# A change to a kernel

A Trainium2 kernel in raw Bass. Each change is traced through the code before it is run; then its result is given, and at the end why.

## The inputs

From the reference program:

~~~python
kernel_name = 'mk_adj_preln_d2_adj_r2_2b9f6e'
~~~

The reference program's inputs, by name, type and shape:

~~~text
x: float32 [3327, 256]
adj: float32 [3327, 3327]
L0_gnn_W_sa: float32 [256, 256]
L0_gnn_a_sa: float32 [1, 512]
L0_gnn_W_gcnb: float32 [256, 256]
L0_gnn_b_gcnb: float32 [256]
L0_gnn_Wa: float32 [1, 512]
L0_gnn_ba: float32 [1]
L0_gnn_Wb: float32 [1, 512]
L0_gnn_bb: float32 [1]
L1_gnn_W: float32 [256, 256]
L1_gnn_b: float32 [256]
~~~

## The kernel

This version passes the check below. Parts that the changes do not touch are left out, as marked.

~~~python
from contextlib import ExitStack
import concourse.bass as bass
from concourse import mybir
F32 = mybir.dt.float32
F16 = mybir.dt.float16
BF16 = mybir.dt.bfloat16
U32 = mybir.dt.uint32
ALU = mybir.AluOpType
ACT = mybir.ActivationFunctionType
P = 128
QUAD = 32
LN_EPS = 1e-5
SUM_EPS = 1e-5
SLOPE = 0.01
def gnn_kernel(nc, x, adj, W_sa, a_sa, W_g, b_g, Wa, ba, Wb, bb, W1, b1, out):
    N, D = x.shape
    PAIRS = -(-N // (2 * P))
    TILES = 2 * PAIRS
    QN = TILES * QUAD
    HALVES = D // P
    LAST = PAIRS - 1
    RING = 8
    LAG = 6
    ONE, G0, T0, HIW = D, D + 2, 2 * D + 2, 2 * D + 4
    LOW = 2 * D + 2
    GROUPS = [(0, 2), (2, 4), (4, 8), (8, PAIRS)]
    BATCHES = [(0, 1), (1, 2), (2, 3), (3, 4), (4, 5), (5, 7), (7, 9), (9, PAIRS)]
    CHUNKS = [(0, 6), (6, PAIRS)]
    SPREAD = [(1, 7), (7, PAIRS)]
    NC = len(CHUNKS)
    ORDER = [LAST - 1, LAST] + list(range(LAST - 1))
    def chunk_of(u):
        return [c for c, (a, b) in enumerate(CHUNKS) if a <= u < b][0]
    def batch_of(i):
        return [n for n, (a, b) in enumerate(BATCHES) if a <= i < b][0]
    def group_of(i):
        return [g for g, (a, b) in enumerate(GROUPS) if a <= i < b][0]
    with ExitStack() as ctx:
        def sb(name, shape, dt=F32):
            return ctx.enter_context(nc.sbuf_tensor(name, shape, dt))
        def ps(name, banks=1):
            return ctx.enter_context(nc.psum_tensor(name, [P, banks * 512], F32))
        def sem(name):
            return ctx.enter_context(nc.semaphore(name))
        sl_store = nc.dram_tensor("sl_store", [PAIRS, 2 * P], F32, kind="Internal").ap()
        adjT_store = nc.dram_tensor("adjT_store", [PAIRS, P, PAIRS * 256], U32, kind="Internal").ap()
        xs = sb("xs", [P, TILES, D])
        HI = sb("HI", [P, TILES, HIW], F16)
        LO = sb("LO", [P, TILES, LOW], F16)
        HI1 = sb("HI1", [P, TILES, D], F16)
        LO1 = sb("LO1", [P, TILES, D], F16)
        stage = sb("stage", [P, 2, 4, QN], BF16)
        adjT = [sb(f"adjT{k}", [P, PAIRS, 2, P, 2], BF16) for k in range(2)]
        Z = sb("Z", [P, RING, 2, 2 * P])
        E2 = sb("E2", [P, RING, 2, 2 * P], BF16)
        srw = sb("srw", [P, TILES, 6])
        sr99 = sb("sr99", [P, TILES])
        sr01 = sb("sr01", [P, TILES])
        el = sb("el", [P, TILES])
        bst = sb("bst", [P, 2, 2, 6])
        mv = sb("mv", [P, PAIRS, 2, 2])
        ve = sb("ve", [P, PAIRS, 2])
        rstd = sb("rstd", [P, PAIRS, 2])
        nmr = sb("nmr", [P, PAIRS, 2])
        unused = sb("unused", [P, 1])
        halfs = sb("halfs", [P, PAIRS, 2])
        epss = sb("epss", [P, PAIRS, 2])
        hf = sb("hf", [P, 2, 2, D])
        hTh = sb("hTh", [P, 2, HALVES, 2 * P], F16)
        hTl = sb("hTl", [P, 2, HALVES, 2 * P], F16)
        ident = sb("ident", [P, P])
        w6 = sb("w6", [P, 6, HALVES])
        w6rest = sb("w6rest", [P, 6, HALVES])
        w6s = sb("w6s", [P, HALVES, 18], BF16)
        scored = sb("scored", [P, 2, 6])
        bias6 = sb("bias6", [P, 6])
        wrows = sb("wrows", [8, P])
        ones = sb("ones", [P, P])
        diag = sb("diag", [P, 2, P])
        bgrep = sb("bgrep", [P, D])
        b1rep = sb("b1rep", [P, D])
        wabs = sb("wabs", [P, 4])
        wmax0 = sb("wmax0", [P, 4])
        wmax = sb("wmax", [P, 4])
        winv = sb("winv", [P, 4])
        wh = sb("wh", [P, HALVES, 2 * D], F16)
        wl = sb("wl", [P, HALVES, 2 * D], F16)
        w1h = sb("w1h", [P, HALVES, D], F16)
        w1l = sb("w1l", [P, HALVES, D], F16)
        degs = sb("degs", [P, TILES])
        degm = sb("degm", [P, TILES])
        drp = sb("drp", [P, TILES])
        drw = sb("drw", [P, TILES])
        selfw = sb("selfw", [P, TILES])
        tcol = sb("tcol", [P, 2, 2])
        ssum = sb("ssum", [P, 2])
        rs = sb("rs", [P, 2])
        rsg = sb("rsg", [P, 2])
        zg = sb("zg", [P, 2, 2])
        eg = sb("eg", [P, 2, 2])
        eg1 = sb("eg1", [P, 2, 2])
        gate = sb("gate", [P, 2, 2])
        gscale = sb("gscale", [P, 2, 2])
        ub = sb("ub", [P, 2, D])
        wm = sb("wm", [P, 2, D])
        wx = sb("wx", [P, 2, D])
        late = sb("late", [P, 8, D])
        wsg = [late[:, 0:2], late[:, 2:4]]
        w1 = late[:, 4:6]
        arep = late[:, 6:8].rearrange("p k d -> p (k d)")
        hp = late[:, 0:2]
        hpw = late[:, 2:4]
        osb = [late[:, 4:6], late[:, 6:8]]
        prod = [wm[:, 0], wm[:, 1], wx[:, 0], wx[:, 1]]
        wdiag = ub[:].rearrange("p e d -> p (e d)").bitcast(BF16)[:, 0:4 * P].rearrange("p (k n) -> p k n", k=4)
        ones16 = ones[:].bitcast(BF16).rearrange("p (n w) -> p n w", w=2)[:, :, 1]
        slw = LO1[:].rearrange("p (m e) d -> p m (e d)", e=2).bitcast(F32)
        adj1 = [adjT[1][:], adjT[0][:],
                stage[:].rearrange("p e b q -> p (e b q)").rearrange("p (u e i v) -> p u e i v", u=PAIRS, e=2, v=2)]
        accE = ps("accE", 2)
        accA = [ps("accA0", 2), ps("accA1", 2)]
        tp = ps("tp")
        pw = ps("pw")
        dn = accA[1]
        def bank(t, e):
            return t[:, 512 * e:512 * e + 512]
# ... lines 127 to 154 left out
        hf_ok = sem("hf_ok")
        hT_ps = sem("hT_ps")
        hTh_ok = sem("hTh_ok")
        hTl_ok = sem("hTl_ok")
        proj = sem("proj")
        srw_ok = sem("srw_ok")
# ... lines 161 to 166 left out
        el_ok = sem("el_ok")
        dn_ps = sem("dn_ps")
        hi_ok = sem("hi_ok")
        lo_ok = sem("lo_ok")
# ... lines 171 to 186 left out
        unit_done = sem("unit_done")
        a_done = sem("a_done")
        zg_ok = sem("zg_ok")
        eg_ok = sem("eg_ok")
        gate_c = sem("gate_c")
        gate_ok = sem("gate_ok")
        gscale_ok = sem("gscale_ok")
        ub_ok = sem("ub_ok")
        bg_ok = sem("bg_ok")
        rs_c = sem("rs_c")
        rs_ok = sem("rs_ok")
        rsg_ok = sem("rsg_ok")
        wm_ok = sem("wm_ok")
        wx_ok = sem("wx_ok")
        half_ok = sem("half_ok")
        x1_ok = sem("x1_ok")
        hf1_ok = sem("hf1_ok")
        hT1_ps = sem("hT1_ps")
        hT1h_ok = sem("hT1h_ok")
        hT1l_ok = sem("hT1l_ok")
        dn1_ps = sem("dn1_ps")
        hi1_ok = sem("hi1_ok")
        lo1_ok = sem("lo1_ok")
        adj_ld = [[sem(f"adj_ld{c}_{b}") for b in range(3)] for c in range(NC)]
        part_done = [sem(f"part_done{c}") for c in range(NC)]
        hp_ok = sem("hp_ok")
        hpw_c = sem("hpw_c")
        hpw_ok = sem("hpw_ok")
        bgb_ok = sem("bgb_ok")
        tcol_ok = sem("tcol_ok")
        degm_ok = sem("degm_ok")
        drp_ok = sem("drp_ok")
        drw_ok = sem("drw_ok")
        selfw_ok = sem("selfw_ok")
        tile_done = sem("tile_done")
        y_ok = sem("y_ok")
        o_ok = sem("o_ok")
        o_out = [sem("o_out0"), sem("o_out1")]
        def load_x(engine, g, quadrants=range(4)):
            u0, u1 = GROUPS[g]
            for b in quadrants:
                full = u1 if (b < 3 or u1 < PAIRS) else PAIRS - 1
                src = bass.AP(x.tensor, (QN * b + 64 * u0) * D, [[2 * D, QUAD], [64 * D, full - u0], [1, 2 * D]])
                dst = xs[32 * b:32 * b + 32, 2 * u0:2 * full, :].rearrange("p (u v) d -> p u (v d)", v=2)
# ... lines 231 to 238 left out
        def x_count(g):
            return 16 * (4 if g < len(GROUPS) - 1 else 6)
        def adj_count(m, c):
            return 16 * (4 * (m + 1) if m < LAST else 4 * LAST + 12)
        def out_count(k, b):
            return 16 * sum({LAST: 3, LAST - 2: 2}.get(ORDER[j], 1) for j in range(k + 1) if j % 2 == b)
        block = ctx.enter_context(nc.Block())
        @block.sync
        def _(sp):
            load_x(sp, 0, (0, 1))
            sp.dma_start(wsg[0], W_sa.rearrange("(h p) o -> p h o", p=P)).then_inc(wsg_in, 16)
            for k, w in enumerate((ba, bb)):
                sp.dma_start(bias6[:, 1 + k:2 + k], bass.AP(w.tensor, 0, [[0, P], [1, 1]])).then_inc(bias_in, 16)
            sp.dma_start(w1, W1.rearrange("(h p) o -> p h o", p=P)).then_inc(w1_in, 16)
            sp.wait_ge(wsg_in, 32)
            sp.wait_ge(pads, 2)
            load_x(sp, 1)
            load_x(sp, 2)
            load_x(sp, 3)
            def spread_left(g):
                a, b = SPREAD[g]
                sp.wait_ge(srw_ok, b)
                sp.dma_start(bass.AP(sl_store.tensor, 2 * P * a, [[1, P], [P, 2 * (b - a)]]), srw[:, 2 * a:2 * b, 3],
                             allow_slow_non_contiguous=True).then_inc(sl_out[g], 16)
                sp.wait_ge(sl_out[g], 16)
                sp.dma_start(slw[:, a:b], bass.AP(sl_store.tensor, 2 * P * a, [[0, P], [2 * P, b - a], [1, 2 * P]])
                             ).then_inc(sl_in[g], 16)
            def keep_adj(m):
                sp.wait_ge(tr_ok, NC * (m + 1))
                sp.dma_start(adjT_store[m], adjT[m % 2][:].rearrange("p u e i v -> p (u e i v)").bitcast(U32)
                             ).then_inc(stored[m % 2], 16)
            sp.dma_start(bgrep[:], bass.AP(b_g.tensor, 0, [[0, P], [1, D]])).then_inc(rep_in, 16)
            sp.dma_start(b1rep[:], bass.AP(b1.tensor, 0, [[0, P], [1, D]])).then_inc(rep_in, 16)
            sp.wait_ge(adj_in[1], adj_count(1, 1))
            spread_left(0)
            keep_adj(0)
            spread_left(1)
            for m in range(1, LAST - 1):
                keep_adj(m)
            for b in range(2):
                sp.wait_ge(stored[b], 16 * len(range(b, LAST - 1, 2)))
            sp.wait_ge(tr_ok, NC * PAIRS)
            for k in range(2, PAIRS):
                for c, (u0, u1) in enumerate(CHUNKS):
                    if k >= 3:
                        sp.wait_ge(part_done[c], k - 2)
                    dst = adj1[k % 3][:, u0:u1].rearrange("p u e i v -> p (u e i v)").bitcast(U32)
                    sp.dma_start(dst, adjT_store[ORDER[k], :, 256 * u0:256 * u1]).then_inc(adj_ld[c][k % 3], 16)
        @block.gpsimd
        def _(pool):
            pool.memset(ident[:], 0.0).then_inc(id0, 1)
            pool.memset(ones[:], 1.0).then_inc(consts, 1)
            pool.memset(halfs[:], -0.5).then_inc(consts, 1)
            pool.memset(epss[:], LN_EPS).then_inc(consts, 1)
            pool.memset(HI[:, :, ONE:G0], 1.0).then_inc(consts, 1)
            pool.wait_ge(id0, 1)
            pool.affine_select(out=ident[:], in_=ident[:], compare_op=ALU.not_equal, fill=1.0, base=0,
                               pattern=[[-1, P]], channel_multiplier=1).then_inc(consts, 1)
            def load_adj(m, c):
                u0, u1 = CHUNKS[c]
                if m >= 1:
# ... lines 300 to 303 left out
                for b in range(4):
                    w0, w1_ = 64 * u0, min(64 * u1, QN if b < 3 else QN - 1)
                    base = m * 64 * N + QN * b + w0
                    if m < LAST:
# ... lines 308 to 314 left out
            def inv_stds(n):
                a, b = BATCHES[n]
                pool.wait_ge(stats, b)
                pool.tensor_tensor(ve[:, a:b], mv[:, a:b, :, 1], epss[:, 0:b - a], ALU.add).then_inc(vplus, 1)
                pool.wait_ge(vplus, n + 1)
                pool.tensor_tensor(rstd[:, a:b], ve[:, a:b], halfs[:, 0:b - a], ALU.pow).then_inc(rstd_ok, 1)
            def score_parts(i):
                pool.wait_ge(srw_ok, i + 1)
                tiles = slice(2 * i, 2 * i + 2)
                pool.tensor_scalar(sr99[:, tiles], srw[:, tiles, 0], 1.0 - SLOPE, None, ALU.mult).then_inc(sr99_ok, 1)
                pool.tensor_scalar(sr01[:, tiles], srw[:, tiles, 0], -SLOPE, None, ALU.mult).then_inc(sr99_ok, 1)
            def gate_columns(i):
# ... lines 327 to 335 left out
                pool.tensor_tensor(LO[:, tiles, 2 * D:LOW], tcol[:], HI[:, tiles, T0:HIW],
                                   ALU.subtract).then_inc(tc_ok, 1)
            def score_weight_parts():
                pool.wait_ge(wprep, 2 * HALVES)
                pool.wait_ge(w6_ok, 2)
                part = [w6s[:, :, 6 * j:6 * j + 6].rearrange("p h k -> p k h") for j in range(3)]
                pool.tensor_copy(part[0], w6[:]).then_inc(w6s_ok, 1)
                pool.wait_ge(w6s_ok, 1)
                pool.tensor_tensor(w6rest[:], w6[:], part[0], ALU.subtract).then_inc(w6r_ok, 1)
                pool.wait_ge(w6r_ok, 1)
                pool.tensor_copy(part[1], w6rest[:]).then_inc(w6s_ok, 1)
                pool.wait_ge(w6s_ok, 2)
                pool.tensor_tensor(part[2], w6rest[:], part[1], ALU.subtract).then_inc(w6s_ok, 1)
            pool.wait_ge(consts, 5)
            inv_stds(0)
# ... lines 351 to 366 left out
            def with_bias(m):
                pool.wait_ge(gate_ok, m + 1)
                if m == 0:
                    pool.wait_ge(rep_in, 32)
                else:
                    pool.wait_ge(wx_ok, m)
                for e in range(2):
# ... lines 374 to 378 left out
            def residual(m):
                pool.wait_ge(wx_ok, m + 1)
                pool.tensor_scalar(wx[:], wx[:], 0.5, 0.5, ALU.mult, ALU.add).then_inc(half_ok, 1)
                pool.wait_ge(half_ok, m + 1)
                tiles = slice(2 * m, 2 * m + 2)
                pool.tensor_tensor(xs[:, tiles], xs[:, tiles], wx[:], ALU.add).then_inc(x1_ok, 1)
            def inv_std1(m):
                pool.wait_ge(stats1, m + 1)
                pool.tensor_tensor(ve[:, m], mv[:, m, :, 1], epss[:, 0], ALU.add).then_inc(vplus1, 1)
                pool.wait_ge(vplus1, m + 1)
                pool.tensor_tensor(rstd[:, m], ve[:, m], halfs[:, 0], ALU.pow).then_inc(rstd1_ok, 1)
# ... lines 390 to 421 left out
        def _(act):
# ... lines 423 to 429 left out
            def norm(i):
                act.wait_ge(x_in[group_of(i)], x_count(group_of(i)))
                act.wait_ge(nmr_ok, batch_of(i) + 1)
                if i >= 2:
                    act.wait_ge(hT_ps, i - 1)
                for e in range(2):
                    act.activation(hf[:, i % 2, e], xs[:, 2 * i + e], ACT.Relu, bias=nmr[:, i, e:e + 1],
                                   scale=rstd[:, i, e:e + 1]).then_inc(hf_ok, 1)
            def turned(i):
                act.wait_ge(hT_ps, i + 1)
                if i >= 2:
                    act.wait_ge(dn_ps, 2 * i - 2)
                act.activation(hTh[:, i % 2].rearrange("p h n -> p (h n)"), tp[:], ACT.Copy).then_inc(hTh_ok, 1)
            def first_weights(k):
                act.wait_ge(winv_ok, 1 if k < 2 else 2)
                src = wsg[k] if k < 2 else w1
                dst = wh[:, :, k * D:(k + 1) * D] if k < 2 else w1h[:]
                act.activation(dst, src, ACT.Copy, scale=winv[:, (0, 1, 3)[k]:(0, 1, 3)[k] + 1]).then_inc(whi_ok, 1)
            def first_halves(i):
                src = dn[:].rearrange("p (e k d) -> p e k d", e=2, k=2)
                for e in range(2):
                    act.wait_ge(dn_ps, 2 * i + e + 1)
                    dst = bass.AP(HI[:].tensor, (2 * i + e) * HIW, [[TILES * HIW, P], [G0, 2], [1, D]])
                    act.activation(dst, src[:, e], ACT.Copy).then_inc(hi_ok, 1)
            def left_first():
                act.wait_ge(wide, 1)
                act.activation(slw[:, 0], bank(accE, 1)[:, 0:2 * P], ACT.Copy).then_inc(left_ok, 1)
            def leaky(m, u):
                n = m * PAIRS + u
                if n == 0:
                    act.wait_ge(left_ok, 1)
                if u == 0 and m in [a for a, _ in SPREAD]:
                    act.wait_ge(sl_in[[a for a, _ in SPREAD].index(m)], 16)
                if m == 0:
# ... lines 464 to 471 left out
            def expo(m, u):
                n = m * PAIRS + u
                act.wait_ge(pl_ok, n + 1)
                for v in range(2):
                    t = 2 * u + v
                    ins = act.activation(Z[:, n % RING, v], Z[:, n % RING, v], ACT.Exp, bias=sr01[:, t:t + 1],
                                         scale=-1.0)
                ins.then_inc(exp_ok, 1)
            def gate_exp(m):
                act.wait_ge(zg_ok, m + 1)
                act.activation(eg[:], zg[:], ACT.Exp, scale=-1.0).then_inc(eg_ok, 1)
            def gated_b(m):
                act.wait_ge(gscale_ok, m + 1)
                if m >= 1:
                    act.wait_ge(bg_ok, m)
                act.activation(degs[:, 2 * m:2 * m + 2], accA[m % 2][:].rearrange("p (e n) -> p e n", e=2)[:, :, 0],
                               ACT.Copy)
                for e in range(2):
                    act.activation(ub[:, e], bank(accA[m % 2], e)[:, 2:D + 2], ACT.Copy,
                                   scale=gscale[:, e, 1:2]).then_inc(ub_ok, 1)
            def half_tanh(m):
                act.wait_ge(wm_ok, 2 * m + 2)
                if m >= 1:
                    act.wait_ge(x1_ok, m)
                act.activation(wx[:], wm[:], ACT.Tanh, scale=0.5).then_inc(wx_ok, 1)
            def norm1(m):
                act.wait_ge(x1_ok, m + 1)
                act.wait_ge(nmr1_ok, m + 1)
                act.wait_ge(hT1_ps, m) if m else act.wait_ge(hT_ps, PAIRS)
                for e in range(2):
                    act.activation(hf[:, 0, e], xs[:, 2 * m + e], ACT.Relu, bias=nmr[:, m, e:e + 1],
                                   scale=rstd[:, m, e:e + 1]).then_inc(hf1_ok, 1)
            def turned1(m):
                act.wait_ge(hT1_ps, m + 1)
                act.wait_ge(dn1_ps, m) if m else act.wait_ge(dn_ps, 2 * PAIRS)
                act.activation(hTh[:, 0].rearrange("p h n -> p (h n)"), tp[:], ACT.Copy).then_inc(hT1h_ok, 1)
            def first_halves1(m):
                act.wait_ge(dn1_ps, m + 1)
                act.activation(HI1[:, 2 * m:2 * m + 2, :], pw[:].rearrange("p (e d) -> p e d", e=2),
                               ACT.Copy).then_inc(hi1_ok, 1)
            norm(0)
            turned(0)
            first_weights(0)
            first_weights(1)
            norm(1)
            for s in range(PAIRS + 5):
                if s == 0:
                    first_halves(0)
                if s + 1 < PAIRS:
                    turned(s + 1)
                if s + 2 < PAIRS:
                    norm(s + 2)
                if 0 <= s - 4 < PAIRS:
                    expo(0, s - 4)
                if 0 < s < PAIRS:
                    first_halves(s)
                if s == 1:
                    left_first()
                if 0 <= s - 3 < PAIRS:
                    leaky(0, s - 3)
                if s == 9:
                    first_weights(2)
            act.wait_ge(srw_ok, PAIRS)
            act.activation(el[:], srw[:, :, 3], ACT.Exp, scale=SLOPE).then_inc(el_ok, 1)
            gate_exp(0)
            gated_b(0)
            for m in range(1, PAIRS):
                for u in range(PAIRS + 1):
                    if u == 1 and m >= 2:
                        norm1(m - 2)
                    if u == 6 and m >= 3:
                        first_halves1(m - 3)
                    if u == 7:
                        half_tanh(m - 1)
                    if u == 9:
                        gate_exp(m)
                        if m >= 2:
                            turned1(m - 2)
                    if u == 12:
                        gated_b(m)
                    if u < PAIRS:
                        leaky(m, u)
                    if u >= 1:
                        expo(m, u - 1)
            norm1(LAST - 1)
            first_halves1(LAST - 2)
            half_tanh(LAST)
            turned1(LAST - 1)
            first_halves1(LAST - 1)
            norm1(LAST)
            turned1(LAST)
            first_halves1(LAST)
            def store_out(k):
                m = ORDER[k]
                if k == LAST:
                    for e in range(2):
                        act.wait_ge(o_ok, k + 1 + e)
                        dst = bass.AP(out.tensor, (m * 64 + e) * D, [[QN * D, 4], [2 * D, QUAD], [1, D]])
                        act.dma_start(dst, osb[k % 2][:, e]).then_inc(o_out[k % 2], 16)
                    return
                act.wait_ge(o_ok, k + 1)
                if m < LAST:
                    dst = bass.AP(out.tensor, m * (64 * D), [[QN * D, 4], [2 * D, QUAD], [1, 2 * D]])
                    act.dma_start(dst, osb[k % 2].rearrange("p e d -> p (e d)")).then_inc(o_out[k % 2], 16)
                    return
                dst = bass.AP(out.tensor, m * (64 * D), [[QN * D, 3], [2 * D, QUAD], [1, 2 * D]])
                act.dma_start(dst, osb[k % 2][0:96].rearrange("p e d -> p (e d)")).then_inc(o_out[k % 2], 16)
                dst = bass.AP(out.tensor, (3 * QN + 64 * m) * D, [[2 * D, QUAD - 1], [1, 2 * D]])
                act.dma_start(dst, osb[k % 2][96:P - 1].rearrange("p e d -> p (e d)")).then_inc(o_out[k % 2], 16)
                dst = bass.AP(out.tensor, (N - 1) * D, [[D, 1], [1, D]])
                act.dma_start(dst, osb[k % 2][P - 1:P, 0]).then_inc(o_out[k % 2], 16)
# ... lines 583 to 587 left out
        def _(pe):
            def transposes(dst, src):
                for h in range(HALVES):
                    for e in range(2):
                        ins = pe.transpose(dst[:, (2 * h + e) * P:(2 * h + e + 1) * P],
                                           src[:, e, h * P:(h + 1) * P], ident[:])
                return ins
            def turn(i):
                pe.wait_ge(hf_ok, 2 * i + 2)
                if i >= 1:
                    pe.wait_ge(hTl_ok, i)
                transposes(tp, hf[:, i % 2]).then_inc(hT_ps, 1)
            def keep_busy(n):
                for _ in range(n):
                    pe.matmul(accA[0][:, 0:2 * P], ones[:].bitcast(BF16)[:, 0:P], ones[:].bitcast(BF16), start=True,
                              stop=True)
            def turn_weights():
                pe.wait_ge(wrows_in, 32)
                pe.transpose(pw[:, 0:8], wrows[:], ident[0:8, 0:8]).then_inc(wturn, 1)
            def project(i):
                if i == 0:
                    pe.wait_ge(w6s_ok, 3)
                pe.wait_ge(hTl_ok, i + 1)
                if i >= 1:
                    pe.wait_ge(srw_ok, i)
                for e in range(2):
                    for h in range(HALVES):
                        rows = slice(e * P, (e + 1) * P)
                        pe.matmul(pw[:, 18 * e:18 * e + 18], hTh[:, i % 2, h, rows], w6s[:, h], start=(h == 0),
                                  stop=False)
                        ins = pe.matmul(pw[:, 18 * e:18 * e + 12], hTl[:, i % 2, h, rows], w6s[:, h, 0:12],
                                        start=False, stop=(h == HALVES - 1))
                ins.then_inc(proj, 1)
            def widen_first():
                pe.wait_ge(diag_ok, 1)
                pe.matmul(bank(accE, 1)[:, 0:2 * P], ones[:], diag[:].rearrange("p e n -> p (e n)"), start=True,
                          stop=True).then_inc(wide, 1)
            def dense(i):
                if i == 0:
                    pe.wait_ge(wlo_ok, 2)
                pe.wait_ge(hTl_ok, i + 1)
                for e in range(2):
                    if i >= 1:
                        pe.wait_ge(lo_ok, 2 * i - 1 + e)
                    rows = slice(e * P, (e + 1) * P)
                    for h in range(HALVES):
                        pe.matmul(bank(dn, e), hTh[:, i % 2, h, rows], wh[:, h], start=(h == 0), stop=False)
                        pe.matmul(bank(dn, e), hTh[:, i % 2, h, rows], wl[:, h], start=False, stop=False)
                        ins = pe.matmul(bank(dn, e), hTl[:, i % 2, h, rows], wh[:, h], start=False,
                                        stop=(h == HALVES - 1))
                    ins.then_inc(dn_ps, 1)
            def spread_weights(k0, k1, n):
                pe.wait_ge(wdiag_ok, n)
                pe.matmul(accE[:, 0:(k1 - k0) * P], ones16, wdiag[:, k0:k1].rearrange("p k n -> p (k n)"),
                          start=True, stop=True).then_inc(wspread, 1)
            def neighbours(m, u):
                if u in [a for a, _ in CHUNKS]:
                    pe.wait_ge(tr_ok, NC * m + chunk_of(u) + 1)
                if u == 0 and m >= 2:
                    pe.wait_ge(ub_ok, 2 * (m - 1))
                if u == 0 and m == 1:
                    pe.wait_ge(lo_ok, 2 * PAIRS)
                if m == 0:
                    pe.wait_ge(lo_ok, 2 * u + 2)
                    pe.wait_ge(tc_ok, u + 1)
                for v in range(2):
                    t = 2 * u + v
                    for e in range(2):
                        w = adjT[m % 2][:, u, e, :, v]
                        dst = bank(accA[m % 2], e)
                        pe.matmul(dst[:, 0:D + 4], w, HI[:, t, ONE:HIW], start=(t == 0), stop=False)
                        ins = pe.matmul(dst[:, 2:D + 4], w, LO[:, t, D:LOW], start=False, stop=(t == TILES - 1))
                if u == LAST:
                    ins.then_inc(a_done, 1)
            def unit(m, u):
                n = m * PAIRS + u
                pe.wait_ge(e2_ok, n + 1)
                if n == 0:
                    pe.wait_ge(wmax_c, 3)
                    pe.wait_ge(left_ok, 1)
                if u == 0 and m >= 1:
                    pe.wait_ge(wm_ok, 2 * m)
                if m == 0:
                    pe.wait_ge(lo_ok, 2 * u + 2)
                for v in range(2):
                    t = 2 * u + v
                    for e in range(2):
                        zhi = Z[:, n % RING, v, e * P:(e + 1) * P].bitcast(BF16).rearrange(
                            "p (i w) -> p i w", w=2)[:, :, 1]
                        zlo = E2[:, n % RING, v, e * P:(e + 1) * P]
                        dst = bank(accE, e)
                        pe.matmul(dst[:, 0:D + 1], zhi, HI[:, t, 0:D + 1], start=(t == 0), stop=False)
                        pe.matmul(dst[:, 0:D], zhi, LO[:, t, 0:D], start=False, stop=False)
                        ins = pe.matmul(dst[:, 0:D + 1], zlo, HI[:, t, 0:D + 1], start=False,
                                        stop=(t == TILES - 1))
                ins.then_inc(unit_done, 1)
            def turn1(m):
                pe.wait_ge(hf1_ok, 2 * m + 2)
                pe.wait_ge(hT1l_ok, m) if m else pe.wait_ge(hTl_ok, PAIRS)
                transposes(tp, hf[:, 0]).then_inc(hT1_ps, 1)
            def dense1(m):
                if m == 0:
                    pe.wait_ge(wlo_ok, 3)
                    pe.wait_ge(srw_ok, PAIRS)
                else:
                    pe.wait_ge(lo1_ok, m)
                pe.wait_ge(hT1l_ok, m + 1)
                for e in range(2):
                    rows = slice(e * P, (e + 1) * P)
                    dst = pw[:, e * D:(e + 1) * D]
                    for h in range(HALVES):
                        pe.matmul(dst, hTh[:, 0, h, rows], w1h[:, h], start=(h == 0), stop=False)
                        pe.matmul(dst, hTh[:, 0, h, rows], w1l[:, h], start=False, stop=False)
                        ins = pe.matmul(dst, hTl[:, 0, h, rows], w1h[:, h], start=False, stop=(h == HALVES - 1))
                ins.then_inc(dn1_ps, 1)
            SETS = [accA[1], accA[0], accE]
            def pooled(k, u):
                m = ORDER[k]
                if u == 0:
                    if k == 0:
                        pe.wait_ge(ub_ok, 2 * LAST)
                    elif k == 1:
                        pe.wait_ge(ub_ok, 2 * PAIRS)
                    elif k == 2:
                        pe.wait_ge(wm_ok, 2 * PAIRS)
                    else:
                        pe.wait_ge(y_ok, 2 * (k - 2))
                if k >= 2 and u in [a for a, _ in CHUNKS]:
                    pe.wait_ge(adj_ld[chunk_of(u)][k % 3], 16 * ((k - 2) // 3 + 1))
                if k < 3:
                    pe.wait_ge(lo1_ok, u + 1)
                for v in range(2):
                    t = 2 * u + v
                    for e in range(2):
                        w = adj1[k % 3][:, u, e, :, v]
                        dst = bank(SETS[k % 3], e)[:, 0:D]
                        pe.matmul(dst, w, HI1[:, t, :], start=(t == 0), stop=False)
                        ins = pe.matmul(dst, w, LO1[:, t, :], start=False, stop=(t == TILES - 1))
                if u + 1 in [b for _, b in CHUNKS]:
                    ins.then_inc(part_done[chunk_of(u)], 1)
            def pooled_tile(k, e):
                if e == 0:
                    pe.wait_ge(y_ok, 2 * (k - 2))
                for u in range(PAIRS):
                    if e == 0 and u in [a for a, _ in CHUNKS]:
                        pe.wait_ge(adj_ld[chunk_of(u)][k % 3], 16 * ((k - 2) // 3 + 1))
                    for v in range(2):
# ... lines 735 to 764 left out
                if s + 1 < PAIRS:
                    project(s + 1)
            for u in range(PAIRS - 4, PAIRS):
                neighbours(0, u)
                unit(0, u - 1)
            unit(0, LAST)
            for u in range(PAIRS):
                neighbours(1, u)
            for m in range(1, LAST):
                for u in range(PAIRS):
                    unit(m, u)
                    if u >= LAG:
                        neighbours(m + 1, u - LAG)
                    if m >= 2 and u == 11:
                        dense1(m - 2)
                for u in range(PAIRS - LAG, PAIRS):
                    neighbours(m + 1, u)
                turn1(m - 1)
            for u in range(PAIRS):
                unit(LAST, u)
                if u >= 4:
                    pooled(0, u - 4)
                if u == 11:
                    dense1(LAST - 2)
            pooled(0, 9)
            turn1(LAST - 1)
            for u in range(4):
                pooled(1, u)
            dense1(LAST - 1)
            for u in range(4, 10):
                pooled(1, u)
            for u in range(2):
                pooled(2, u)
            turn1(LAST)
            for u in range(2, 5):
                pooled(2, u)
            dense1(LAST)
            for u in range(5, 8):
                pooled(2, u)
            for k in range(2):
                for u in range(10, PAIRS):
                    pooled(k, u)
            for u in range(8, PAIRS):
                pooled(2, u)
            for k in range(3, LAST):
                for u in range(PAIRS):
                    pooled(k, u)
            for e in range(2):
                pooled_tile(LAST, e)
        @block.vector
        def _(dve):
# ... lines 816 to 830 left out
            def minus_mean(n):
                a, b = BATCHES[n]
                dve.wait_ge(rstd_ok, n + 1)
                dve.scalar_tensor_tensor(out=nmr[:, a:b], in0=mv[:, a:b, :, 0], scalar=-1.0, in1=rstd[:, a:b],
                                         op0=ALU.mult, op1=ALU.mult).then_inc(nmr_ok, 1)
            def score_weights():
                dve.wait_ge(wsg_in, 32)
                dve.wait_ge(arep_in, 16)
                for h in range(HALVES):
                    for k, dst in enumerate((w6[:, 3, h:h + 1], w6[:, 0, h:h + 1])):
                        dve.tensor_tensor_reduce(out=prod[2 * h + k], in0=wsg[0][:, h, :],
                                                 in1=arep[:, k * D:(k + 1) * D], scale=1.0, scalar=0.0, op0=ALU.mult,
                                                 op1=ALU.add, accum_out=dst).then_inc(wprep, 1)
            def largest(k0, k1):
                for k in range(k0, k1):
                    src = [wsg[0].rearrange("p h d -> p (h d)"), wsg[1].rearrange("p h d -> p (h d)"),
                           w6[:, 4:6, :].rearrange("p k h -> p (k h)"), w1.rearrange("p h d -> p (h d)")][k]
                    dve.tensor_reduce(out=wabs[:, k:k + 1], in_=src, axis=mybir.AxisListType.X, op=ALU.max,
                                      apply_absolute_value=True).then_inc(wabs_ok, 1)
            def on_diagonal(k0, k1):
                dve.wait_ge(wabs_ok, k1)
                for k in range(k0, k1):
                    ins = dve.tensor_scalar(wdiag[:, k], ident[:], wabs[:, k:k + 1], None, ALU.mult)
                ins.then_inc(wdiag_ok, 1)
            def scales(k0, k1, done):
                dve.wait_ge(wspread, done)
                dve.tensor_reduce(out=wmax0[:, k0:k1],
                                  in_=accE[:, 0:(k1 - k0) * P].rearrange("p (k n) -> p k n", k=k1 - k0),
                                  axis=mybir.AxisListType.X, op=ALU.max).then_inc(wmax_c, 1)
                dve.wait_ge(wmax_c, 2 * done - 1)
                dve.tensor_scalar(wmax[:, k0:k1], wmax0[:, k0:k1], 1e-30, None, ALU.max).then_inc(wmax_c, 1)
                dve.wait_ge(wmax_c, 2 * done)
                dve.reciprocal(winv[:, k0:k1], wmax[:, k0:k1]).then_inc(winv_ok, 1)
            def second_weights(k):
                dve.wait_ge(whi_ok, k + 1)
                dve.wait_ge(winv_ok, 1 if k < 2 else 2)
                src = wsg[k] if k < 2 else w1
                hi = wh[:, :, k * D:(k + 1) * D] if k < 2 else w1h[:]
                lo = wl[:, :, k * D:(k + 1) * D] if k < 2 else w1l[:]
                col = (0, 1, 3)[k]
                dve.scalar_tensor_tensor(out=lo, in0=src, scalar=winv[:, col:col + 1], in1=hi, op0=ALU.mult,
                                         op1=ALU.subtract).then_inc(wlo_ok, 1)
            def turned_second(i):
                dve.wait_ge(hTh_ok, i + 1)
                dve.tensor_tensor(hTl[:, i % 2].rearrange("p h n -> p (h n)"), tp[:],
                                  hTh[:, i % 2].rearrange("p h n -> p (h n)"), ALU.subtract).then_inc(hTl_ok, 1)
            def take_scores(i):
                dve.wait_ge(proj, i + 1)
# ... lines 879 to 886 left out
            def diagonal_first():
                dve.wait_ge(srw_ok, 1)
                for e in range(2):
                    ins = dve.tensor_scalar(diag[:, e], ident[:], srw[:, e, 3:4], None, ALU.mult)
                ins.then_inc(diag_ok, 1)
            def second_halves(i):
                for e in range(2):
                    dve.wait_ge(hi_ok, 2 * i + e + 1)
                    first = bass.AP(HI[:].tensor, (2 * i + e) * HIW, [[TILES * HIW, P], [G0, 2], [1, D]])
                    dve.tensor_tensor(LO[:, 2 * i + e, 0:2 * D].rearrange("p (k d) -> p k d", k=2),
                                      bank(dn, e).rearrange("p (k d) -> p k d", k=2), first,
                                      ALU.subtract).then_inc(lo_ok, 1)
            def turn_adj(m, c):
                u0, u1 = CHUNKS[c]
                dve.wait_ge(adj_in[c], adj_count(m, c))
                if m >= 2:
                    if m == 2:
                        dve.wait_ge(unit_done, u1)
                    else:
                        dve.wait_ge(a_done, m - 1)
                    dve.wait_ge(mask_ok, (m - 2) * PAIRS + u1)
                    dve.wait_ge(stored[m % 2], 16 * (m // 2))
                for e in range(2):
                    src = stage[:, e].bitcast(U32).rearrange("p b (u r) -> p b u r", r=QUAD)[:, :, u0:u1]
                    dst = adjT[m % 2][:, u0:u1, e].rearrange("p u (b c) v -> p b u (c v)", b=4).bitcast(U32)
                    ins = dve.transpose(dst, src)
                ins.then_inc(tr_ok, 1)
            def mask(m, u):
                n = m * PAIRS + u
                dve.wait_ge(exp_ok, n + 1)
                dve.wait_ge(tr_ok, NC * m + chunk_of(u) + 1)
                rows = adjT[m % 2][:, u].rearrange("p e i v -> p v (e i)")
                dve.tensor_tensor(Z[:, n % RING], rows, Z[:, n % RING], ALU.mult).then_inc(mask_ok, 1)
            def split(m, u):
                n = m * PAIRS + u
                dve.wait_ge(mask_ok, n + 1)
                hi = Z[:, n % RING].bitcast(BF16).rearrange("p v (i w) -> p v i w", w=2)[:, :, :, 1]
                dve.tensor_tensor(E2[:, n % RING], Z[:, n % RING], hi, ALU.subtract).then_inc(e2_ok, 1)
            def gate_args(m):
                dve.wait_ge(a_done, m + 1)
                for e in range(2):
                    ins = dve.scalar_tensor_tensor(out=zg[:, e], in0=bank(accA[m % 2], e)[:, D + 2:D + 4],
                                                   scalar=wmax[:, 2:3], in1=srw[:, 2 * m + e, 1:3], op0=ALU.mult,
                                                   op1=ALU.add)
                ins.then_inc(zg_ok, 1)
            def gates(m):
                dve.wait_ge(eg_ok, m + 1)
                dve.tensor_scalar(eg1[:], eg[:], 1.0, None, ALU.add).then_inc(gate_c, 1)
                dve.wait_ge(gate_c, m + 1)
                if m >= 1:
                    dve.wait_ge(ub_ok, 2 * m)
                    dve.wait_ge(bg_ok, m)
                dve.reciprocal(gate[:], eg1[:]).then_inc(gate_ok, 1)
                dve.wait_ge(gate_ok, m + 1)
                dve.tensor_tensor(gscale[:], gate[:], bass.AP(wmax[:].tensor, 0, [[4, P], [0, 2], [1, 2]]),
                                  ALU.mult).then_inc(gscale_ok, 1)
            def row_sums(m):
                if m == 0:
                    dve.wait_ge(el_ok, 1)
                dve.wait_ge(unit_done, (m + 1) * PAIRS)
                for e in range(2):
                    ins = dve.scalar_tensor_tensor(out=ssum[:, e:e + 1], in0=el[:, 2 * m + e:2 * m + e + 1],
                                                   scalar=SUM_EPS, in1=bank(accE, e)[:, D:D + 1], op0=ALU.mult,
                                                   op1=ALU.add)
                ins.then_inc(rs_c, 1)
                dve.wait_ge(rs_c, m + 1)
                dve.reciprocal(rs[:], ssum[:]).then_inc(rs_ok, 1)
                dve.wait_ge(rs_ok, m + 1)
                dve.tensor_tensor(rsg[:], rs[:], gscale[:, :, 0], ALU.mult).then_inc(rsg_ok, 1)
                dve.wait_ge(rsg_ok, m + 1)
                dve.wait_ge(bg_ok, m + 1)
                for e in range(2):
                    dve.scalar_tensor_tensor(out=wm[:, e], in0=bank(accE, e)[:, 0:D], scalar=rsg[:, e:e + 1],
                                             in1=wm[:, e], op0=ALU.mult, op1=ALU.add).then_inc(wm_ok, 1)
            def row_stats1(m):
                dve.wait_ge(x1_ok, m + 1)
                for e in range(2):
                    ins = dve.bn_stats(bst[:, 0, e], xs[:, 2 * m + e])
                ins.then_inc(bnr1, 1)
                dve.wait_ge(bnr1, m + 1)
                for e in range(2):
                    ins = dve.bn_aggr(mv[:, m, e], bst[:, 0, e])
                ins.then_inc(stats1, 1)
            def minus_mean1(m):
                dve.wait_ge(rstd1_ok, m + 1)
                dve.scalar_tensor_tensor(out=nmr[:, m], in0=mv[:, m, :, 0], scalar=-1.0, in1=rstd[:, m],
                                         op0=ALU.mult, op1=ALU.mult).then_inc(nmr1_ok, 1)
            def turned_second1(m):
                dve.wait_ge(hT1h_ok, m + 1)
                dve.tensor_tensor(hTl[:, 0].rearrange("p h n -> p (h n)"), tp[:],
                                  hTh[:, 0].rearrange("p h n -> p (h n)"), ALU.subtract).then_inc(hT1l_ok, 1)
            def second_halves1(m):
                dve.wait_ge(hi1_ok, m + 1)
                dve.tensor_tensor(LO1[:, 2 * m:2 * m + 2, :], pw[:].rearrange("p (e d) -> p e d", e=2),
                                  HI1[:, 2 * m:2 * m + 2, :], ALU.subtract).then_inc(lo1_ok, 1)
            def gate_weights():
                dve.wait_ge(wturn, 1)
                rows = pw[:, 0:8].rearrange("p (k r) -> p k r", k=2)
                dve.tensor_copy(w6[:, 4:6, :], rows[:, :, 0:2]).then_inc(w6_ok, 1)
                dve.tensor_copy(w6[:, 1:3, :], rows[:, :, 2:4]).then_inc(w6_ok, 1)
                dve.wait_ge(w6_ok, 2)
            row_stats(0)
            row_stats(1)
            dve.wait_ge(wsg_in, 32)
            largest(0, 1)
            minus_mean(0)
            largest(1, 2)
            on_diagonal(0, 2)
# ... lines 995 to 1028 left out
                    minus_mean(5)
                if s == 10:
                    second_weights(2)
                if s in turns:
                    turn_adj(*turns[s])
                if 0 <= s - 4 < PAIRS:
                    mask(0, s - 4)
                    split(0, s - 4)
            turn_adj(2, 0)
            gate_args(0)
            gates(0)
            for m in range(1, PAIRS):
                for u in range(PAIRS):
                    if u == 4:
                        row_sums(m - 1)
                        if m == 1:
                            turn_adj(2, 1)
                    if u == 6:
                        gate_args(m)
                    if u == 7 and m >= 3:
                        second_halves1(m - 3)
                    if u == 8 and m + 2 < PAIRS:
                        turn_adj(m + 2, 0)
                    if u == 9:
                        gates(m)
                    if u == 10:
                        row_stats1(m - 1)
                        if m >= 2:
                            turned_second1(m - 2)
                    if u == 12:
                        minus_mean1(m - 1)
                    mask(m, u)
                    split(m, u)
                if m + 2 < PAIRS:
                    turn_adj(m + 2, 1)
            row_sums(LAST)
            second_halves1(LAST - 2)
            turned_second1(LAST - 1)
            row_stats1(LAST)
            second_halves1(LAST - 1)
            minus_mean1(LAST)
            turned_second1(LAST)
            second_halves1(LAST)
            def degrees():
                dve.wait_ge(ub_ok, 2 * PAIRS)
                dve.tensor_scalar(degm[:], degs[:], 1.0, None, ALU.max).then_inc(degm_ok, 1)
                dve.wait_ge(degm_ok, 1)
                dve.reciprocal(drp[:], degm[:]).then_inc(drp_ok, 1)
                dve.wait_ge(drp_ok, 1)
                dve.tensor_scalar(drw[:], drp[:], wmax[:, 3:4], None, ALU.mult).then_inc(drw_ok, 1)
                dve.tensor_scalar(selfw[:], drp[:], 1.0, wmax[:, 3:4], ALU.add, ALU.mult).then_inc(selfw_ok, 1)
                dve.wait_ge(drw_ok, 1)
            def pooled_out(k, e):
                t = 2 * ORDER[k] + e
                dve.scalar_tensor_tensor(out=[wx, wm][k % 2][:, e], in0=bank([accA[1], accA[0], accE][k % 3], e)[:, 0:D],
                                         scalar=drw[:, t:t + 1], in1=hpw[:, e], op0=ALU.mult,
                                         op1=ALU.add).then_inc(y_ok, 1)
            def output(k):
                m = ORDER[k]
# ... lines 1088 to 1113 left out
_INS = ['x', 'adj', 'L0_gnn_W_sa', 'L0_gnn_a_sa', 'L0_gnn_W_gcnb', 'L0_gnn_b_gcnb', 'L0_gnn_Wa', 'L0_gnn_ba',
        'L0_gnn_Wb', 'L0_gnn_bb', 'L1_gnn_W', 'L1_gnn_b']
def kernel(**inputs):
# ... lines 1117 to 1122 left out
    for name in _INS:
        a = _np.ascontiguousarray(inputs[name])
        arrays[f"in_{name}_dram"] = a
        args.append(nc.dram_tensor(f"in_{name}_dram", a.shape, _mybir.dt.from_np(a.dtype), kind="ExternalInput").ap())
    shape = inputs['x'].shape
    args.append(nc.dram_tensor("out_0_dram", shape, _mybir.dt.float32, kind="ExternalOutput").ap())
# ... lines 1129 to 1132 left out
~~~

## The check

Each version is built for the chip and then run in the instruction-level simulator with its race detector on. The run must end, and the outputs must be finite and agree with the reference within bounds. A version can fail by a data race, a semaphore race, a deadlock, NaN or inf, wrong values, a read of memory that it has not written, or a refusal by the build. The simulator fills memory that was never written with NaN and refuses most reads of bytes that still belong to an earlier tile. The race detector takes semaphore waits and drains, with what follows from them, as order. Queue order serves between TensorE's matmuls and transposes, except in the row-tile case below; on another engine it does not order a compute instruction's write after an earlier compute instruction's read, whatever the distance. It also counts as data races, when nothing orders them, two engines on one PSUM bank and 32-partition quadrant, reads included; two matmuls from different row tiles of one tiling mode into one bank and quadrant; and two Pool instructions in which different Q7 cores both read or both write the same 16 partitions, the cores being counted from each operand's start partition. A wait on an engine's compute instruction covers its earlier compute instructions. Most reads of SBUF or PSUM bytes last written under another tensor's name are refused, padding included.

## Change 1, to the kernel above

~~~diff
--- before.py
+++ after.py
@@ -66,8 +66,8 @@
         halfs = sb("halfs", [P, PAIRS, 2])
         epss = sb("epss", [P, PAIRS, 2])
         hf = sb("hf", [P, 2, 2, D])
-        hTh = sb("hTh", [P, 2, HALVES, 2 * P], F16)
-        hTl = sb("hTl", [P, 2, HALVES, 2 * P], F16)
+        hTx = sb("hTx", [P, 2, 2, HALVES, 2 * P], F16)
+        hfx = sb("hfx", [P, 2, HALVES, 2, P], F16)
         ident = sb("ident", [P, P])
         w6 = sb("w6", [P, 6, HALVES])
         w6rest = sb("w6rest", [P, 6, HALVES])
@@ -105,6 +105,7 @@
         wm = sb("wm", [P, 2, D])
         wx = sb("wx", [P, 2, D])
         late = sb("late", [P, 8, D])
+        hTh, hTl = hTx[:, :, 0], hTx[:, :, 1]
         wsg = [late[:, 0:2], late[:, 2:4]]
         w1 = late[:, 4:6]
         arep = late[:, 6:8].rearrange("p k d -> p (k d)")
@@ -201,9 +202,9 @@
         half_ok = sem("half_ok")
         x1_ok = sem("x1_ok")
         hf1_ok = sem("hf1_ok")
-        hT1_ps = sem("hT1_ps")
-        hT1h_ok = sem("hT1h_ok")
-        hT1l_ok = sem("hT1l_ok")
+        hf1h_ok = sem("hf1h_ok")
+        hf1l_ok = sem("hf1l_ok")
+        hT1_in = sem("hT1_in")
         dn1_ps = sem("dn1_ps")
         hi1_ok = sem("hi1_ok")
         lo1_ok = sem("lo1_ok")
@@ -273,12 +274,24 @@
             spread_left(0)
             keep_adj(0)
             spread_left(1)
+            def turn_rows1(m):
+                sp.wait_ge(hf1l_ok, m + 1)
+                if m >= 1:
+                    sp.wait_ge(dn1_ps, m)
+                sp.dma_start_transpose(hTx[:, 0].rearrange("p a h (e i) -> p (a h e) i", e=2),
+                                       hfx[:].rearrange("p a h e d -> p (a h e d)")).then_inc(hT1_in, 16)
             for m in range(1, LAST - 1):
                 keep_adj(m)
+                if m >= 2:
+                    turn_rows1(m - 2)
+            for m in range(LAST - 1, LAST + 1):
+                turn_rows1(m - 2)
             for b in range(2):
                 sp.wait_ge(stored[b], 16 * len(range(b, LAST - 1, 2)))
             sp.wait_ge(tr_ok, NC * PAIRS)
             for k in range(2, PAIRS):
+                if k in (3, 4):
+                    turn_rows1(LAST - 4 + k)
                 for c, (u0, u1) in enumerate(CHUNKS):
                     if k >= 3:
                         sp.wait_ge(part_done[c], k - 2)
@@ -497,14 +510,16 @@
             def norm1(m):
                 act.wait_ge(x1_ok, m + 1)
                 act.wait_ge(nmr1_ok, m + 1)
-                act.wait_ge(hT1_ps, m) if m else act.wait_ge(hT_ps, PAIRS)
+                act.wait_ge(hf1l_ok, m) if m else act.wait_ge(hT_ps, PAIRS)
                 for e in range(2):
                     act.activation(hf[:, 0, e], xs[:, 2 * m + e], ACT.Relu, bias=nmr[:, m, e:e + 1],
                                    scale=rstd[:, m, e:e + 1]).then_inc(hf1_ok, 1)
-            def turned1(m):
-                act.wait_ge(hT1_ps, m + 1)
-                act.wait_ge(dn1_ps, m) if m else act.wait_ge(dn_ps, 2 * PAIRS)
-                act.activation(hTh[:, 0].rearrange("p h n -> p (h n)"), tp[:], ACT.Copy).then_inc(hT1h_ok, 1)
+            def rounded1(m):
+                act.wait_ge(hf1_ok, 2 * m + 2)
+                if m >= 1:
+                    act.wait_ge(hT1_in, 16 * m)
+                act.activation(hfx[:, 0].rearrange("p h e d -> p e h d"),
+                               hf[:, 0].rearrange("p e (h d) -> p e h d", h=HALVES), ACT.Copy).then_inc(hf1h_ok, 1)
             def first_halves1(m):
                 act.wait_ge(dn1_ps, m + 1)
                 act.activation(HI1[:, 2 * m:2 * m + 2, :], pw[:].rearrange("p (e d) -> p e d", e=2),
@@ -539,14 +554,14 @@
                 for u in range(PAIRS + 1):
                     if u == 1 and m >= 2:
                         norm1(m - 2)
+                    if u == 2 and m >= 2:
+                        rounded1(m - 2)
                     if u == 6 and m >= 3:
                         first_halves1(m - 3)
                     if u == 7:
                         half_tanh(m - 1)
                     if u == 9:
                         gate_exp(m)
-                        if m >= 2:
-                            turned1(m - 2)
                     if u == 12:
                         gated_b(m)
                     if u < PAIRS:
@@ -554,12 +569,12 @@
                     if u >= 1:
                         expo(m, u - 1)
             norm1(LAST - 1)
+            rounded1(LAST - 1)
             first_halves1(LAST - 2)
             half_tanh(LAST)
-            turned1(LAST - 1)
             first_halves1(LAST - 1)
             norm1(LAST)
-            turned1(LAST)
+            rounded1(LAST)
             first_halves1(LAST)
             def store_out(k):
                 m = ORDER[k]
@@ -681,17 +696,13 @@
                         ins = pe.matmul(dst[:, 0:D + 1], zlo, HI[:, t, 0:D + 1], start=False,
                                         stop=(t == TILES - 1))
                 ins.then_inc(unit_done, 1)
-            def turn1(m):
-                pe.wait_ge(hf1_ok, 2 * m + 2)
-                pe.wait_ge(hT1l_ok, m) if m else pe.wait_ge(hTl_ok, PAIRS)
-                transposes(tp, hf[:, 0]).then_inc(hT1_ps, 1)
             def dense1(m):
                 if m == 0:
                     pe.wait_ge(wlo_ok, 3)
                     pe.wait_ge(srw_ok, PAIRS)
                 else:
                     pe.wait_ge(lo1_ok, m)
-                pe.wait_ge(hT1l_ok, m + 1)
+                pe.wait_ge(hT1_in, 16 * (m + 1))
                 for e in range(2):
                     rows = slice(e * P, (e + 1) * P)
                     dst = pw[:, e * D:(e + 1) * D]
@@ -779,7 +790,6 @@
                         dense1(m - 2)
                 for u in range(PAIRS - LAG, PAIRS):
                     neighbours(m + 1, u)
-                turn1(m - 1)
             for u in range(PAIRS):
                 unit(LAST, u)
                 if u >= 4:
@@ -787,7 +797,6 @@
                 if u == 11:
                     dense1(LAST - 2)
             pooled(0, 9)
-            turn1(LAST - 1)
             for u in range(4):
                 pooled(1, u)
             dense1(LAST - 1)
@@ -795,7 +804,6 @@
                 pooled(1, u)
             for u in range(2):
                 pooled(2, u)
-            turn1(LAST)
             for u in range(2, 5):
                 pooled(2, u)
             dense1(LAST)
@@ -971,10 +979,11 @@
                 dve.wait_ge(rstd1_ok, m + 1)
                 dve.scalar_tensor_tensor(out=nmr[:, m], in0=mv[:, m, :, 0], scalar=-1.0, in1=rstd[:, m],
                                          op0=ALU.mult, op1=ALU.mult).then_inc(nmr1_ok, 1)
-            def turned_second1(m):
-                dve.wait_ge(hT1h_ok, m + 1)
-                dve.tensor_tensor(hTl[:, 0].rearrange("p h n -> p (h n)"), tp[:],
-                                  hTh[:, 0].rearrange("p h n -> p (h n)"), ALU.subtract).then_inc(hT1l_ok, 1)
+            def rounded_second1(m):
+                dve.wait_ge(hf1h_ok, m + 1)
+                dve.tensor_tensor(hfx[:, 1].rearrange("p h e d -> p e h d"),
+                                  hf[:, 0].rearrange("p e (h d) -> p e h d", h=HALVES),
+                                  hfx[:, 0].rearrange("p h e d -> p e h d"), ALU.subtract).then_inc(hf1l_ok, 1)
             def second_halves1(m):
                 dve.wait_ge(hi1_ok, m + 1)
                 dve.tensor_tensor(LO1[:, 2 * m:2 * m + 2, :], pw[:].rearrange("p (e d) -> p e d", e=2),
@@ -1043,6 +1052,8 @@
                         row_sums(m - 1)
                         if m == 1:
                             turn_adj(2, 1)
+                    if u == 5 and m >= 2:
+                        rounded_second1(m - 2)
                     if u == 6:
                         gate_args(m)
                     if u == 7 and m >= 3:
@@ -1053,8 +1064,6 @@
                         gates(m)
                     if u == 10:
                         row_stats1(m - 1)
-                        if m >= 2:
-                            turned_second1(m - 2)
                     if u == 12:
                         minus_mean1(m - 1)
                     mask(m, u)
@@ -1062,12 +1071,12 @@
                 if m + 2 < PAIRS:
                     turn_adj(m + 2, 1)
             row_sums(LAST)
+            rounded_second1(LAST - 1)
             second_halves1(LAST - 2)
-            turned_second1(LAST - 1)
             row_stats1(LAST)
             second_halves1(LAST - 1)
             minus_mean1(LAST)
-            turned_second1(LAST)
+            rounded_second1(LAST)
             second_halves1(LAST)
             def degrees():
                 dve.wait_ge(ub_ok, 2 * PAIRS)
~~~

### Trace

**Step 1. The diff, in order.**
- Buffers: `hTh` and `hTl` become views of `hTx` [P,2,2,HALVES,2P] F16. `hfx` [P,2,HALVES,2,P] F16 is new.
- Semaphores: `hT1_ps`, `hT1h_ok`, `hT1l_ok` go; `hf1h_ok`, `hf1l_ok`, `hT1_in` come.
- SP: `turn_rows1(m)` transposes `hfx` into `hTx[:, 0]` by DMA. It is called inside the `keep_adj` loop, twice after it, and at `k in (3, 4)` of the adjacency reload loop.
- ACT: `norm1` waits on `hf1l_ok`. `turned1` becomes `rounded1`, moved to u == 2 and to the tail.
- PE: `turn1` and its three calls go. `dense1` waits `hT1_in` 16(m+1).
- DVE: `turned_second1` becomes `rounded_second1`, at u == 5 and in the tail.

**Step 2. Shape constants.** `tp` has 512 columns and takes HALVES·2·P, so HALVES = 2 and D = 256. The u == 12 branch of the DVE loop must run to give `nmr1_ok`, so PAIRS ≥ 13. At 14 the PAIRS-sized tensors (11288 B per pair) would pass the space limit in step 3. So PAIRS = 13, LAST = 12, TILES = 26, QN = 832.

**Step 3. Does SBUF still fit?** Per partition:
- `xs` 26624, `HI` 26832, `LO` 26728, `HI1` and `LO1` 26624, `stage` 13312, `adjT` 26624: 146744.
- `Z` 16384, `E2` 8192, `hf` 4096, `hTx` 4096, `late` 8192, `ub`/`wm`/`wx` 6144, `wh`/`wl` 4096, `w1h`/`w1l` 2048, `ident`/`ones`/`diag` 2048, `bgrep`/`b1rep` 2048, `wrows` 512: 57856.
- Small tensors 2708.

That gives 207308, and `hfx` adds 2048: 209356. The Trainium skill's SBUF page gives 224 − 16, about 208 KiB. By these sums about 3,500 bytes remain.

**Step 4. Is the transpose legal and the mapping right?** The source is [128, 1024] F16, 2 bytes, in SBUF. The destination is SBUF, [128, 8, 128], with blocks in order (a h e). Source columns are (a h e d), so block j of the source, turned, should hold d on partitions and i on columns. `dense1` reads `hTh[:, 0, h, e*P:(e+1)*P]`, which is that block. The skill's DMA page allows a transpose from SP with a 2-byte dtype and partitions a multiple of 16. How the builder treats a three-dimensional destination is not settled by printed lines. Only one queue transposes, so the two-stream hazard does not arise.

**Step 5. Who writes `hfx` and `hf`, and who might overwrite them early?** `rounded1` waits `hf1_ok` 2m+2, then `hT1_in` 16m before rewriting `hfx[:, 0]`. `rounded_second1` waits `hf1h_ok` m+1, which follows that DMA completion, so `hfx[:, 1]` is free too. `norm1(m)` waits `hf1l_ok` m, which follows both readers of `hf[:, 0]`. For m = 0, `hT_ps` 13 covers PE's old reads. Each access has a semaphore edge.

**Step 6. Is `hTx[:, 0]` free for the DMA?** For m ≥ 1, `dn1_ps` m covers `dense1(m-1)`. For m = 0, `hf1l_ok` 1 descends from `x1_ok`, `wm_ok` and then `unit_done` 13, which comes after PE's layer-0 reads. That descent also covers the ACT and DVE writes those matmuls waited for.

**Step 7. Middle trip, m = 5.** SP runs `keep_adj(5)`, needing `tr_ok` 12, given by `turn_adj(5, 1)` at the end of DVE trip 3. `turn_rows1(3)` needs `hf1l_ok` 4 (DVE trip 5, u = 5) and `dn1_ps` 3 (`dense1(2)`, PE trip 4). `dense1(3)`, PE trip 5 at u = 11, needs `hT1_in` 64, which this gives. `rounded1(3)` needs `hT1_in` 48, from `turn_rows1(2)`. DVE's `turn_adj(7, 0)` at u = 8 needs `stored[1]` 48, from `keep_adj(5)`, already issued ahead of `turn_rows1(3)`. No cycle in the steady state.

**Step 8. After the keep loop.** `range(1, 11)` ends with `keep_adj(10)` and `turn_rows1(8)`. The next loop gives `turn_rows1(9)` and `turn_rows1(10)`. The latter needs `hf1l_ok` 11 (DVE trip 12, u = 5) and `dn1_ps` 10 (`dense1(9)`, PE trip 11). Both are reachable. The k = 2 loads follow without a `part_done` wait.

**Step 9. k = 3 on SP.** `turn_rows1(LAST - 4 + 3)` is `turn_rows1(11)`. It needs `hf1l_ok` 12 and `dn1_ps` 11, the latter from `dense1(10)` at `unit(LAST, 11)`. It completes, and `hT1_in` reaches 192. The loads then wait `sp.wait_ge(part_done[c], k - 2)`: `part_done[0]` ≥ 1, then `part_done[1]` ≥ 1.

**Step 10. Where does PE raise these?** `part_done[0]` rises at `pooled(0, 5)`, inside the LAST unit loop. `part_done[1]` rises only when u + 1 = 13, at `pooled(0, 12)`. PE's tail order is: `pooled(0, 9)`, `pooled(1, 0..3)`, `dense1(11)`, `pooled(1, 4..9)`, `pooled(2, 0..1)`, `pooled(2, 2..4)`, `dense1(LAST)`, `pooled(2, 5..7)`, and only then `for k in range(2): for u in range(10, PAIRS)`. So `pooled(0, 12)` lies behind `dense1(12)`.

**Step 11. Can `dense1(12)` pass?** It does `pe.wait_ge(hT1_in, 16 * (m + 1))` = 208. Thirteen transposes are needed, and the thirteenth is `turn_rows1(LAST - 4 + 4)` = `turn_rows1(12)`, issued at k == 4. SP reaches k == 4 only past its k = 3, c = 1 wait on `part_done[1]` ≥ 1. The cycle is: SP waits for PE's `pooled(0, 12)`; PE waits at `dense1(12)` for SP's `turn_rows1(12)`. No other engine increments `part_done[1]` or `hT1_in`. The old `turn1(LAST)` ran on PE and did not depend on SP's reload loop beyond `k = 2`.

**Step 12. The rest, briefly.** DVE's last `second_halves1(LAST)` waits `hi1_ok` 13, hence `dn1_ps` 13, so it stalls too. ACT stalls in `first_halves1(LAST)`. `output`, `output_tile` and part of `pooled_tile` are left out, but they come later and cannot release the cycle.

**Step 13. Weighing.** Space, buffer reuse and steady-state order close. Builder acceptance of the transpose form is the one open item. The circular wait between `part_done[1]` and `hT1_in` holds on every schedule once the tail is reached. The forecast is a deadlock.

Verdict before the run: it deadlocks (chance of passing: 3 in 100).

### Result

The version deadlocked.

~~~text
DeadlockException: Deadlock detected!
simulate(): machine quiescent with 49 timeline(s) still parked — deadlock:
  core 0 I-150: parked on SemWait { wait: SyncWait { sync_type: semaphore, id: 197, ant_name: Some("part_done1"), wait_mode: sem_ge_imm, wait_value: Some(1), wait_reg: None }, receive_overhead_ns: 0 }
  core 0 I-2284: parked on SemWait { wait: SyncWait { sync_type: semaphore, id: 187, ant_name: Some("dn1_ps"), wait_mode: sem_ge_imm, wait_value: Some(13), wait_reg: None }, receive_overhead_ns: 8 }
  core 0 I-6829: parked on SemWait { wait: SyncWait { sync_type: semaphore, id: 186, ant_name: Some("hT1_in"), wait_mode: sem_ge_imm, wait_value: Some(208), wait_reg: None }, receive_overhead_ns: 29 }
~~~

## Trying a fix

Steps 9 to 11 already found this fault. SP is parked on `part_done1` ≥ 1 and the wait for `hT1_in` ≥ 208 is `dense1(LAST)`; `dn1_ps` ≥ 13 is only its consequence. The repair must issue `turn_rows1(LAST)` before the chunk 1 wait at `k = 3`.

~~~diff
--- before.py
+++ after.py
@@ -291,6 +291,7 @@
             sp.wait_ge(tr_ok, NC * PAIRS)
             for k in range(2, PAIRS):
-                if k in (3, 4):
-                    turn_rows1(LAST - 4 + k)
+                if k == 3:
+                    turn_rows1(LAST - 1)
+                    turn_rows1(LAST)
                 for c, (u0, u1) in enumerate(CHUNKS):
                     if k >= 3:
~~~

`turn_rows1(LAST)` needs `hf1l_ok` 13 and `dn1_ps` 12. Both come from the layer-1 chain and `dense1(11)`, with no reload beyond `k = 2`, so `hT1_in` reaches 208 and `pooled(0, 12)` becomes reachable. The later `k = 3` loads serve only `pooled(3, u)`, behind `dense1(12)`. Buffers and counts stay as they are. The remaining risk is hidden until the end: the block order of the three-dimensional transpose destination, or a race that the deadlock masked. Chance of passing: 80 in 100.

The patched version passed the check.

The run confirms that all thirteen transposes are issued and the tail ends with right values; the patched version was not run on a chip. The patch cures the fault. It gives up an overlap: the `k = 3` load of chunk 0 now also waits for `turn_rows1(LAST)`, so for `hf1l_ok` 13 and `dn1_ps` 12. By the code, calling `turn_rows1(LAST)` between the two chunks, ahead of the `part_done[1]` wait, would free that load from these waits; that form was not run.

## Why change 1 failed

The rule that decides is that each queue takes its waits in order, which follows from the code. Before the change, `turn1(LAST)` stood in PE's own stream, outside SP's reload order. The Trainium skill's hang page lists an unsatisfiable set of semaphore waits as a cause, so a chip would hang too (not run).

The trace in hindsight. The forecast was right. Steps 9 to 11 decided it and hold. Step 12's stall in `first_halves1(LAST)` fits the second printed wait, `dn1_ps` ≥ 13.

Step 4 left open whether the transpose form is accepted. The failing version reached simulation, so the build took it, and the patched version keeps it with right values. That the buffers of step 3 fit is settled the same way. The left-out `output` and `pooled_tile` lines did not carry the verdict.

To carry over. When work moves from one engine's stream to another queue that also waits on the first engine, trace the last trips: check that each moved item is issued before any wait whose increment lies behind that item's consumer.
